# TensorE: the first Chebyshev product on the third transposed activation, and its waits on the hi/lo splits

A Trainium2 kernel in raw Bass, reviewed for correctness before it was run.

## The reference

~~~python
import numpy as np
import jax
import jax.numpy as jnp
def _softmax(x, axis=-1):
    return jax.nn.softmax(x, axis=axis)
def _gelu(x):
    return jax.nn.gelu(x, approximate=True)
def _silu(x):
    return jax.nn.silu(x)
def _sigmoid(x):
    return jax.nn.sigmoid(x)
def _layernorm(x, axis=-1, eps=1e-05):
    m = jnp.mean(x, axis=axis, keepdims=True)
    v = jnp.var(x, axis=axis, keepdims=True)
    return (x - m) / jnp.sqrt(v + eps)
def _scatter_add(tgt, idx, src, axis=0):
    return tgt.at[idx].add(src)
def _segment_sum(src, seg, n):
    return jax.ops.segment_sum(src, seg, n)
kernel_name = 'mk_gnn_ffn_d2_gnn_r32_7d6529'
def setup_inputs(seed: int=0):
    np.random.seed(seed)
    _w = jnp.asarray
    def _rec_inputs():
        import jax
        import jax.numpy as jnp
        _gk = jax.random.key(seed)
        x = 7.22e-05 + 1 * jax.random.normal(jax.random.fold_in(_gk, 1), (512, 512), jnp.float32)
        src = jax.random.randint(jax.random.fold_in(_gk, 2), (16384,), 0, 512, jnp.int32)
        dst = jnp.minimum((512 * jax.random.uniform(jax.random.fold_in(_gk, 3), (16384,)) ** 2.0).astype(jnp.int32), 16383)
        _o = jnp.argsort(dst, stable=True)
        src = src[_o]
        dst = dst[_o]
        edge_attr_16 = -0.000585658 + 0.999949 * jax.random.normal(jax.random.fold_in(_gk, 12), (16384, 16), jnp.float32)
        edge_weight = jax.random.uniform(jax.random.fold_in(_gk, 14), (16384,), jnp.float32, 0.0, 0.999996)
        return (x, src, dst, edge_attr_16, edge_weight)
    x, src, dst, edge_attr_16, edge_weight = _rec_inputs()
    def _L0_gnn_setup():
        import jax, jax.numpy as jnp
        import numpy as np
        B = 32
        N = 512
        HID = 512
        H = 8
        E = 8192
        ED = 16
        key = jax.random.key(seed)
        ks = jax.random.split(key, 12)
        x = jax.random.normal(ks[0], (B * N, HID), jnp.float32)
        batch = jnp.repeat(jnp.arange(B, dtype=jnp.int64), N)
        g = jax.random.randint(ks[1], (E,), 0, B)
        src = g * N + jax.random.randint(ks[2], (E,), 0, N)
        dst = g * N + jax.random.randint(ks[3], (E,), 0, N)
        edge_index = jnp.stack([src, dst]).astype(jnp.int64)
        edge_attr = jax.random.normal(ks[4], (E, ED), jnp.float32)
        s = 1.0 / np.sqrt(HID).astype(np.float32)
        Wq = jax.random.normal(ks[5], (HID, HID), jnp.float32) * s
        Wk = jax.random.normal(ks[6], (HID, HID), jnp.float32) * s
        Wv = jax.random.normal(ks[7], (HID, HID), jnp.float32) * s
        Wo = jax.random.normal(ks[8], (HID, HID), jnp.float32) * s
        We = jax.random.normal(ks[9], (ED, H), jnp.float32) * (1.0 / np.sqrt(ED).astype(np.float32))
        bq = jnp.zeros((HID,), jnp.float32)
        bk = jnp.zeros((HID,), jnp.float32)
        bv = jnp.zeros((HID,), jnp.float32)
        bo = jnp.zeros((HID,), jnp.float32)
        be = jnp.zeros((H,), jnp.float32)
        return dict(x=x, batch=batch, edge_index=edge_index, edge_attr=edge_attr, Wq=Wq, bq=bq, Wk=Wk, bk=bk, Wv=Wv, bv=bv, Wo=Wo, bo=bo, We=We, be=be, num_graphs=B)
    _L0_gnn_all = _L0_gnn_setup()
    _L0_gnn_in = {k: v for k, v in _L0_gnn_all.items() if k in ('Wq', 'bq', 'Wk', 'bk', 'Wv', 'bv', 'Wo', 'bo', 'We', 'be')}
    del _L0_gnn_all
    def _L0_ffn_setup():
        import jax, jax.numpy as jnp
        import numpy as np
        TOP_K = 2
        def quick_gelu(x):
            return x * jax.nn.sigmoid(1.702 * x)
        key = jax.random.key(seed)
        ks = jax.random.split(key, 6)
        B, S, H, I, E = (8, 128, 512, 1024, 8)
        s_h = 1.0 / np.sqrt(H).astype(np.float32)
        s_i = 1.0 / np.sqrt(I).astype(np.float32)
        return {'hidden_states': jax.random.normal(ks[0], (B, S, H), jnp.float32), 'router_w': jax.random.normal(ks[1], (H, E), jnp.float32) * s_h, 'router_b': jnp.zeros((E,), jnp.float32), 'gate_up_proj': jax.random.normal(ks[2], (E, H, 2 * I), jnp.float32) * s_h, 'gate_up_proj_bias': jnp.zeros((E, 2 * I), jnp.float32), 'down_proj': jax.random.normal(ks[3], (E, I, H), jnp.float32) * s_i, 'down_proj_bias': jnp.zeros((E, H), jnp.float32)}
    _L0_ffn_all = _L0_ffn_setup()
    _L0_ffn_in = {k: v for k, v in _L0_ffn_all.items() if k in ('router_w', 'router_b', 'gate_up_proj', 'gate_up_proj_bias', 'down_proj', 'down_proj_bias')}
    del _L0_ffn_all
    def _L1_gnn_setup():
        import jax, jax.numpy as jnp
        import numpy as np
        N, E, D, K = (625, 5000, 512, 5)
        key = jax.random.key(seed)
        ks = jax.random.split(key, 8)
        return {'x': jax.random.normal(ks[0], (N, D), dtype=jnp.float32), 'edge_index': jax.random.randint(ks[1], (2, E), 0, N, dtype=jnp.int64), 'edge_weight': jax.random.uniform(ks[2], (E,), dtype=jnp.float32), 'ln_gamma': jnp.ones((D,), jnp.float32), 'ln_beta': jnp.zeros((D,), jnp.float32), 'cheb_W': jax.random.normal(ks[3], (K, D, D), dtype=jnp.float32) / np.sqrt(D), 'cheb_b': jnp.zeros((D,), jnp.float32), 'lin_W': jax.random.normal(ks[4], (D, D), dtype=jnp.float32) / np.sqrt(D), 'lin_b': jnp.zeros((D,), jnp.float32)}
    _L1_gnn_all = _L1_gnn_setup()
    _L1_gnn_in = {k: v for k, v in _L1_gnn_all.items() if k in ('ln_gamma', 'ln_beta', 'cheb_W', 'cheb_b', 'lin_W', 'lin_b')}
    del _L1_gnn_all
    def _L1_ffn_setup():
        import jax, jax.numpy as jnp
        import numpy as np
        B, S, D, H, E = (4, 64, 512, 1024, 8)
        key = jax.random.key(seed)
        ks = jax.random.split(key, 4)
        x = jax.random.normal(ks[0], (B, S, D), jnp.float32)
        Wr = jax.random.normal(ks[1], (E, D), jnp.float32) * 0.02
        br = jnp.zeros((E,), jnp.float32)
        W1 = jax.random.normal(ks[2], (E, D, H), jnp.float32) * 0.02
        b1 = jnp.zeros((E, H), jnp.float32)
        W2 = jax.random.normal(ks[3], (E, H, D), jnp.float32) * 0.02
        b2 = jnp.zeros((E, D), jnp.float32)
        return {'x': x, 'Wr': Wr, 'br': br, 'W1': W1, 'b1': b1, 'W2': W2, 'b2': b2}
    _L1_ffn_all = _L1_ffn_setup()
    _L1_ffn_in = {k: v for k, v in _L1_ffn_all.items() if k in ('Wr', 'br', 'W1', 'b1', 'W2', 'b2')}
    del _L1_ffn_all
    return {'x': x, 'src': src, 'dst': dst, 'edge_attr_16': edge_attr_16, 'edge_weight': edge_weight, 'L0_gnn_Wq': _L0_gnn_in['Wq'], 'L0_gnn_bq': _L0_gnn_in['bq'], 'L0_gnn_Wk': _L0_gnn_in['Wk'], 'L0_gnn_bk': _L0_gnn_in['bk'], 'L0_gnn_Wv': _L0_gnn_in['Wv'], 'L0_gnn_bv': _L0_gnn_in['bv'], 'L0_gnn_Wo': _L0_gnn_in['Wo'], 'L0_gnn_bo': _L0_gnn_in['bo'], 'L0_gnn_We': _L0_gnn_in['We'], 'L0_gnn_be': _L0_gnn_in['be'], 'L0_ffn_router_w': _L0_ffn_in['router_w'], 'L0_ffn_router_b': _L0_ffn_in['router_b'], 'L0_ffn_gate_up_proj': _L0_ffn_in['gate_up_proj'], 'L0_ffn_gate_up_proj_bias': _L0_ffn_in['gate_up_proj_bias'], 'L0_ffn_down_proj': _L0_ffn_in['down_proj'], 'L0_ffn_down_proj_bias': _L0_ffn_in['down_proj_bias'], 'L1_gnn_ln_gamma': _L1_gnn_in['ln_gamma'], 'L1_gnn_ln_beta': _L1_gnn_in['ln_beta'], 'L1_gnn_cheb_W': _L1_gnn_in['cheb_W'], 'L1_gnn_cheb_b': _L1_gnn_in['cheb_b'], 'L1_gnn_lin_W': _L1_gnn_in['lin_W'], 'L1_gnn_lin_b': _L1_gnn_in['lin_b'], 'L1_ffn_Wr': _L1_ffn_in['Wr'], 'L1_ffn_br': _L1_ffn_in['br'], 'L1_ffn_W1': _L1_ffn_in['W1'], 'L1_ffn_b1': _L1_ffn_in['b1'], 'L1_ffn_W2': _L1_ffn_in['W2'], 'L1_ffn_b2': _L1_ffn_in['b2']}
def reference(x, src, dst, edge_attr_16, edge_weight, L0_gnn_Wq, L0_gnn_bq, L0_gnn_Wk, L0_gnn_bk, L0_gnn_Wv, L0_gnn_bv, L0_gnn_Wo, L0_gnn_bo, L0_gnn_We, L0_gnn_be, L0_ffn_router_w, L0_ffn_router_b, L0_ffn_gate_up_proj, L0_ffn_gate_up_proj_bias, L0_ffn_down_proj, L0_ffn_down_proj_bias, L1_gnn_ln_gamma, L1_gnn_ln_beta, L1_gnn_cheb_W, L1_gnn_cheb_b, L1_gnn_lin_W, L1_gnn_lin_b, L1_ffn_Wr, L1_ffn_br, L1_ffn_W1, L1_ffn_b1, L1_ffn_W2, L1_ffn_b2):
    import jax
    import jax.numpy as jnp
    def _L0_gnn_ref(x, batch, edge_index, edge_attr, Wq, bq, Wk, bk, Wv, bv, Wo, bo, We, be, num_graphs):
        import jax, jax.numpy as jnp
        import numpy as np
        B = 32
        N = 512
        HID = 512
        H = 8
        E = 8192
        ED = 16
        n_total, hid = x.shape
        n = n_total // num_graphs
        hd = hid // H
        scale = 1.0 / jnp.sqrt(jnp.asarray(hd, x.dtype))
        q = (x @ Wq + bq).reshape(num_graphs, n, H, hd)
        k = (x @ Wk + bk).reshape(num_graphs, n, H, hd)
        v = (x @ Wv + bv).reshape(num_graphs, n, H, hd)
        attn = jnp.einsum('bnhd,bmhd->bnmh', q, k) * scale
        eb = edge_attr @ We + be
        b_idx = edge_index[0] // n
        loc_src = edge_index[0] % n
        loc_dst = edge_index[1] % n
        attn = attn.at[b_idx, loc_src, loc_dst].add(eb)
        attn = jax.nn.softmax(attn, axis=2)
        out = jnp.einsum('bnmh,bmhd->bnhd', attn, v).reshape(n_total, hid)
        return out @ Wo + bo
    def _L0_ffn_ref(hidden_states, router_w, router_b, gate_up_proj, gate_up_proj_bias, down_proj, down_proj_bias):
        import jax, jax.numpy as jnp
        import numpy as np
        TOP_K = 2
        def quick_gelu(x):
            return x * jax.nn.sigmoid(1.702 * x)
        B, S, H = hidden_states.shape
        E = router_b.shape[0]
        x = hidden_states.reshape(-1, H)
        T = x.shape[0]
        logits = x @ router_w + router_b
        top_w, sel = jax.lax.top_k(logits, TOP_K)
        top_w = jax.nn.softmax(top_w, axis=-1)
        tok_w = jnp.zeros((T, E), x.dtype).at[jnp.arange(T)[:, None], sel].add(top_w)
        def body(acc, params):
            Wgu, bgu, Wd, bd, w_e = params
            gu = x @ Wgu + bgu
            gate, up = jnp.split(gu, 2, axis=-1)
            act = (up + 1.0) * quick_gelu(gate)
            out = act @ Wd + bd
            return (acc + out * w_e[:, None], None)
        acc0 = jnp.zeros((T, H), x.dtype)
        acc, _ = jax.lax.scan(body, acc0, (gate_up_proj, gate_up_proj_bias, down_proj, down_proj_bias, tok_w.T))
        return acc.reshape(B, S, H)
    def _L1_gnn_ref(x, edge_index, edge_weight, ln_gamma, ln_beta, cheb_W, cheb_b, lin_W, lin_b):
        import jax, jax.numpy as jnp
        import numpy as np
        N, E, D, K = (625, 5000, 512, 5)
        n = x.shape[0]
        mu = jnp.mean(x, axis=-1, keepdims=True)
        var = jnp.mean((x - mu) ** 2, axis=-1, keepdims=True)
        xn = (x - mu) * jax.lax.rsqrt(var + 1e-05) * ln_gamma + ln_beta
        row, col = (edge_index[0], edge_index[1])
        deg = jax.ops.segment_sum(edge_weight, row, num_segments=n)
        dinv = jnp.where(deg > 0, jax.lax.rsqrt(jnp.where(deg > 0, deg, 1.0)), 0.0)
        norm_w = -dinv[row] * edge_weight * dinv[col]
        def prop(h):
            return jax.ops.segment_sum(norm_w[:, None] * h[row], col, num_segments=n)
        Tx0 = xn
        out = jnp.einsum('nd,fd->nf', Tx0, cheb_W[0])
        Tx1 = prop(Tx0)
        out = out + jnp.einsum('nd,fd->nf', Tx1, cheb_W[1])
        for k in range(2, cheb_W.shape[0]):
            Tx2 = 2.0 * prop(Tx1) - Tx0
            out = out + jnp.einsum('nd,fd->nf', Tx2, cheb_W[k])
            Tx0, Tx1 = (Tx1, Tx2)
        out = out + cheb_b
        x_graph = jnp.where(out >= 0, out, 0.01 * out)
        return xn @ lin_W.T + lin_b + x_graph
    def _L1_ffn_ref(x, Wr, br, W1, b1, W2, b2):
        import jax, jax.numpy as jnp
        import numpy as np
        B, S, D, H, E = (4, 64, 512, 1024, 8)
        b, s, d = x.shape
        n = b * s
        e = Wr.shape[0]
        xf = x.reshape(n, d)
        logits = xf @ Wr.T + br
        probs = jax.nn.softmax(logits, axis=-1)
        top2_prob, top2_idx = jax.lax.top_k(probs, 2)
        comb = jnp.zeros((n, e), x.dtype).at[jnp.arange(n)[:, None], top2_idx].add(top2_prob)
        h = jax.nn.gelu(jnp.einsum('nd,edh->enh', xf, W1) + b1[:, None, :], approximate=False)
        o = jnp.einsum('enh,ehd->end', h, W2) + b2[:, None, :]
        y = jnp.einsum('ne,end->nd', comb, o)
        return y.reshape(b, s, d)
    edge_index = jnp.stack([src, dst])
    batch0 = jnp.zeros((512,), jnp.int32)
    x = x + _L0_gnn_ref(_layernorm(x, axis=-1), batch0, edge_index, edge_attr_16, L0_gnn_Wq, L0_gnn_bq, L0_gnn_Wk, L0_gnn_bk, L0_gnn_Wv, L0_gnn_bv, L0_gnn_Wo, L0_gnn_bo, L0_gnn_We, L0_gnn_be, 32)
    x = x + _L0_ffn_ref(_layernorm(x, axis=-1)[None], L0_ffn_router_w, L0_ffn_router_b, L0_ffn_gate_up_proj, L0_ffn_gate_up_proj_bias, L0_ffn_down_proj, L0_ffn_down_proj_bias)[0]
    x = x + _L1_gnn_ref(_layernorm(x, axis=-1), edge_index, edge_weight, L1_gnn_ln_gamma, L1_gnn_ln_beta, L1_gnn_cheb_W, L1_gnn_cheb_b, L1_gnn_lin_W, L1_gnn_lin_b)
    x = x + _L1_ffn_ref(_layernorm(x, axis=-1)[None], L1_ffn_Wr, L1_ffn_br, L1_ffn_W1, L1_ffn_b1, L1_ffn_W2, L1_ffn_b2)[0]
    return x
_drawn_inputs = setup_inputs
def setup_inputs(seed=0):
    import zlib
    import numpy as np
    out = dict(_drawn_inputs(seed))
    spreads = {'L0_gnn_bq': (0.0, 0.1),
     'L0_gnn_bk': (0.0, 0.8),
     'L0_gnn_bv': (0.0, 0.1),
     'L0_gnn_bo': (0.0, 0.1),
     'L0_gnn_be': (0.0, 0.1),
     'L0_ffn_router_b': (0.0, 0.1),
     'L0_ffn_gate_up_proj_bias': (0.0, 0.1),
     'L0_ffn_down_proj_bias': (0.0, 0.1),
     'L1_gnn_ln_gamma': (1.0, 0.2),
     'L1_gnn_ln_beta': (0.0, 0.1),
     'L1_gnn_cheb_b': (0.0, 0.1),
     'L1_gnn_lin_b': (0.0, 0.1),
     'L1_ffn_br': (0.0, 0.8),
     'L1_ffn_b1': (0.0, 0.8),
     'L1_ffn_b2': (0.0, 0.59)}
    factors = {}
    for name, (base, spread) in spreads.items():
        noise = np.random.default_rng([zlib.crc32(name.encode()), seed]).standard_normal(out[name].shape)
        drawn = base * np.exp(spread * noise) if base else spread * noise
        out[name] = jnp.asarray(drawn.astype(out[name].dtype))
    for name, factor in factors.items():
        out[name] = (out[name] * factor).astype(out[name].dtype)
    return out
~~~

## The kernel before

This version passed the check below.

Parts that the change does not touch are left out, as marked.

~~~python
from contextlib import ExitStack
import concourse.bass as bass
from concourse import mybir
from concourse.alu_op_type import AluOpType as ALU
ACT = mybir.ActivationFunctionType
F32 = mybir.dt.float32
F16 = mybir.dt.float16
I32 = mybir.dt.int32
U32 = mybir.dt.uint32
AX_X = mybir.AxisListType.X
P = 128
X_SCALE = 16.0
W_SCALE = 256.0
XW_BACK = 1.0 / (X_SCALE * W_SCALE)
EDGE_SCALE = 4096.0
EB_SCALE = 64.0
LAP_SCALE = 64.0
B_SCALE = 64.0
Y_SCALE = 16.0
LN_EPS = 1e-5
QGELU = 1.702
class Chain:
# ... lines 23 to 31 left out
def build_network(nc, a, out):
    N, D = a["x"].shape
    T = N // P
    K = D // P
    C = a["src"].shape[0] // P
    H, ED = a["WeT"].shape
    HD = D // H
    NG = 32
    GN = N // NG
    GP = P // GN
    NE = a["router_b"].shape[0]
    I0 = a["down"].shape[1]
    I1 = a["W2"].shape[1]
    J = I0 // P
    CAP = (192, 256)
    HALF = 256
    W = 64
    assert I1 == I0 and D == 512 and N == 512 and T == 4 and C % 8 == 0 and GN * H == P
    ctx = ExitStack()
    with ctx:
        def sb(name, shape, dt):
            return ctx.enter_context(nc.sbuf_tensor(name, shape, dt))
        def sem(name):
            return ctx.enter_context(nc.semaphore(name))
        KB = 256
# ... lines 57 to 65 left out
        def view(region, start_kb, n, dt, pattern=None, **sizes):
# ... lines 67 to 70 left out
            return ap.rearrange(pattern, **sizes) if pattern else ap
        xT_hi = view(r_xT, 0, K * N, F16, "p (k n) -> p k n", k=K)
        xT_lo = view(r_xT, 4, K * N, F16, "p (k n) -> p k n", k=K)
        adj = view(r_split, 40, T * N, F32, "p (t n) -> p t n", t=T)
        lap_hi = view(r_lap, 0, T * N, F16, "p (t n) -> p t n", t=T)
        lap_lo = view(r_lap, 4, T * N, F16, "p (t n) -> p t n", t=T)
        attr = view(r_work, 0, C * ED, F32, "p (c d) -> p c d", d=ED)
        EC = 8
        attr_w = [view(r_work, kb, EC * H * ED, F32, "p (c h d) -> p c h d", h=H, d=ED) for kb in (8, 12, 24, 16, 20)]
        AB = len(attr_w)
# ... lines 81 to 104 left out
        GC = 4
        AC = 2
# ... lines 107 to 199 left out
        pb = [ctx.enter_context(nc.psum_tensor(f"pb{i}", [P, 512], F32)) for i in range(8)]
# ... lines 201 to 221 left out
        xf_ready = sem("xf_ready")
        xhi_ready = sem("xhi_ready")
        xlo_ready = sem("xlo_ready")
        qw_hi = sem("qw_hi")
        qw_lo = sem("qw_lo")
# ... lines 227 to 277 left out
        cheb_lo = sem("cheb_lo")
        term_psum = sem("term_psum")
        term_ready = sem("term_ready")
        bhi_ready = sem("bhi_ready")
        blo_ready = sem("blo_ready")
        lin_psum = sem("lin_psum")
        out_done = sem("out_done")
        class Expert:
            def __init__(self, f, all):
# ... lines 287 to 313 left out
                if all:
                    self.share = sem(f"{g}share_step")
                    self.x_hi, self.x_lo = xT_hi, xT_lo
                else:
                    self.x_hi, self.x_lo = xg_hi[f], xg_lo[f]
# ... lines 319 to 346 left out
        ex = [Expert(f, False) for f in range(2)]
        ov = [Expert(f, True) for f in range(2)]
        PAIRS = J // 2
        AHEAD = 2
        LAG = 2
# ... lines 352 to 361 left out
        def overflow(f, eng, body, last=False):
# ... lines 363 to 370 left out
            if not last:
                eng.wait_ge(pass_done, f + 1)
        def cheb_at(m, k, part):
            o = (m * 2 + part) * (K * D) + k * D
            return cheb_all[:, o:o + D]
# ... lines 376 to 457 left out
        def _(pool):
# ... lines 459 to 484 left out
            for i in range(C // EC):
                if i == 3:
                    pool.wait_ge(xhi_ready, K)
                if i >= AB:
                    pool.wait_ge(eb_sum, i - AB + 1)
# ... lines 490 to 496 left out
        def _(act):
# ... lines 498 to 510 left out
            def x_hi(n):
                for k in range(K):
                    act.wait_ge(xt_psum, K * n + k + 1)
                    nc.scalar.activation(xT_hi[:, k, :], pb[4 + k][:, :], ACT.Copy, scale=X_SCALE)\
                        .then_inc(xhi_ready, 1)
            def node_hi(f):
                act.wait_ge(xn_ready, T * (2 if f == 0 else 4))
# ... lines 518 to 564 left out
            with act.Fori(1, C // (2 * GC)) as i:
                for b in range(2):
                    sources(i, b, True)
            act.wait_ge(scatter_psum, 1)
            act.wait_ge(score_psum, T)
# ... lines 570 to 598 left out
            for t in range(T):
                act.wait_ge(lapf_ready, t + 1)
                nc.scalar.activation(lap_hi[:, t, :], lap_f[t], ACT.Copy).then_inc(laphi_ready, 1)
            def expert_step(x, e, w, j, prepare, matrix=False, slot_wait=True):
                b, s = j % 2, e * J + j
                first = isinstance(e, int) and e == 0
# ... lines 605 to 652 left out
            def experts(f):
# ... lines 654 to 657 left out
                for j in range(J):
                    expert_step(x, 0, 0, j, True)
                    if j in (2, 4):
                        spread_read(f, (j - 2) // 2)
                with act.Fori(1, NE - 1) as e:
                    for j in range(J):
                        expert_step(x, e, e, j, True, f == 0)
                for j in range(J):
                    expert_step(x, NE - 1, NE - 1, j, j // 2 + AHEAD < PAIRS)
# ... lines 667 to 693 left out
            for k in range(K):
# ... lines 695 to 697 left out
                act.wait_ge(xf_ready, k + 1)
                nc.scalar.activation(xT_hi[:, k, :], xT_f[k], ACT.Copy).then_inc(xhi_ready, 1)
            act.wait_ge(ex[0].down, NE * J * ex[0].tiles)
            for q in range(AHEAD):
                for half in range(2):
                    weight_hi(ex[1], 0, q, half)
            for i in range(4):
                for t in range(T):
                    act.wait_ge(term_ready, T * i + t + 1)
                    if i >= 1:
                        act.wait_ge(term_psum, T * (i + 1))
                    nc.scalar.activation(bk_hi[:, t, :], bk[i % 2][:, t, :], ACT.Copy,
                                         scale=B_SCALE if i < 3 else B_SCALE / 2).then_inc(bhi_ready, 1)
# ... lines 711 to 718 left out
        def _(dve):
            ch = Chain(dve, dch)
            V = nc.vector
# ... lines 722 to 740 left out
            def x_lo(n):
                for k in range(K):
                    dve.wait_ge(xhi_ready, K * n + k + 1)
                    V.scalar_tensor_tensor(xT_lo[:, k, :], pb[4 + k][:, :], X_SCALE, xT_hi[:, k, :], ALU.mult,
                                           ALU.subtract).then_inc(xlo_ready, 1)
            def node_lo(f):
                for t in range(T):
# ... lines 748 to 794 left out
            EARLY = 4
# ... lines 796 to 845 left out
            def one_hots(i, b, free, windowed):
                if free:
                    dve.wait_ge(hot_used, i * 2 + (b - 1))
                at = bass.ds(i * (2 * GC) + b * GC, GC)
                if windowed:
                    V.tensor_tensor(rel_hot[b], bc(iota_n[:, 0:W], 1, GC), bc(rel_h[:, at], 2, W), ALU.is_equal)\
                        .then_inc(rel_ready, 1)
                for c in range(AC, GC):
                    one = bass.ds(i * (2 * GC) + (b * GC + c), 1)
                    V.tensor_scalar(src_hot[b][:, c, :], iota_n[:, :], src_f[:, one], None, ALU.is_equal)
                if windowed:
                    dve.wait_ge(rel_ready, i * 2 + (b + 1))
                    for dst, w in ((dst_hi, w_h16), (dst_lo, w_l16)):
                        V.tensor_tensor(dst[b][:, :, 0:W], rel_hot[b], bc(w[:, at], 2, W), ALU.mult)
                else:
                    for c in range(GC):
# ... lines 862 to 865 left out
                for s, eb in enumerate((eb_hi, eb_lo)):
                    last = V.tensor_tensor(ebd[b][:, :, s, :].rearrange("p c (g h) -> p c g h", h=H),
                                           bc(dl_hot[:, at, :], 3, H), bc(eb[:, at, :], 2, GN), ALU.mult)
                last.then_inc(hot_ready, 1)
            def all_one_hots(windowed):
                one_hots(0, 0, False, windowed)
                one_hots(0, 1, False, windowed)
                with dve.Fori(1, C // (2 * GC)) as i:
                    one_hots(i, 0, True, windowed)
                    one_hots(i, 1, True, windowed)
            dve.wait_ge(score_psum, T)
            dve.wait_ge(base_ready, 1)
            narrow = dve.value_load(flag_i[0:1, 0:1], min_val=0, max_val=1)
            with dve.If(narrow):
                all_one_hots(True)
            with dve.Else():
                all_one_hots(False)
# ... lines 883 to 1066 left out
            def experts(f):
# ... lines 1068 to 1072 left out
                for j in range(J):
                    expert_step(x, 0, 0, j, True)
                    if j == 0:
                        turned(f)
# ... lines 1077 to 1083 left out
                with dve.Fori(1, NE - 1) as e:
                    for j in range(J):
                        expert_step(x, e, e, j, True, f == 0)
                for j in range(J):
                    expert_step(x, NE - 1, NE - 1, j, j // 2 + AHEAD < PAIRS)
# ... lines 1089 to 1101 left out
            def rest(f):
                x = ov[f]
                def body(e, w):
# ... lines 1105 to 1120 left out
                    V.tensor_copy(settled[:, bass.ds(e + 16 * f, 1)], rank_e[:, 0:1])
                overflow(f, dve, body, last=True)
                V.memset(settled[:, 16 * f:16 * f + 1], 0.0).then_inc(pass_done, 1)
            prime(0)
            experts(0)
            rest(0)
            layernorm(2, xn, again=True)
            for k in range(K):
                dve.wait_ge(xhi_ready, 2 * K + k + 1)
                V.tensor_tensor(xT_lo[:, k, :], xT_f[k], xT_hi[:, k, :], ALU.subtract).then_inc(xlo_ready, 1)
            for q in range(AHEAD):
                for half in range(2):
                    weight_lo(ex[1], 0, q, half)
            def term(i, t):
                dve.wait_ge(term_psum, T * i + t + 1)
                p = pb[4 * (i % 2) + t][:, :]
                if i < 2:
# ... lines 1138 to 1163 left out
            for t in range(T):
                dve.wait_ge(lin_psum, t + 1)
                (ch.add if t < T - 1 else ch.link)(V.scalar_tensor_tensor(
                    x_sb[:, t, :], pb[4 + t][:, :], XW_BACK, x_sb[:, t, :], ALU.mult, ALU.add))
# ... lines 1168 to 1184 left out
        def _(pe):
            MM = nc.tensor.matmul
            def mm3(o, sh, sl, mh, ml, start, stop):
                MM(o, sh, mh, start=start, stop=False)
                MM(o, sh, ml, start=False, stop=False)
                return MM(o, sl, mh, start=False, stop=stop)
            def transpose_x(n):
                for k in range(K):
# ... lines 1193 to 1196 left out
                    last.then_inc(xt_psum, 1)
            def x_split(n):
                pe.wait_ge(xhi_ready, K * (n + 1))
                pe.wait_ge(xlo_ready, K * (n + 1))
            pe.wait_ge(tables, 9)
            transpose_x(0)
# ... lines 1203 to 1206 left out
            nc.tensor.transpose(pb[1][0:1, P:P + C], span[:, 2:3], ident[:, :]).then_inc(edge_cols, 1)
            x_split(0)
            for m in range(2):
                pe.wait_ge(qw_hi, m + 1)
# ... lines 1211 to 1218 left out
                for c in range(K):
                    for k in range(K):
                        at = slice(c * P, (c + 1) * P)
                        last = mm3(pb[4 * (1 - m) + c][:, :], qkvo_hi[m][:, k, at], qkvo_lo[m][:, k, at],
                                   xT_hi[:, k, :], xT_lo[:, k, :], k == 0, k == K - 1)
                    last.then_inc(qk_psum, 1)
            pe.wait_ge(qw_hi, 3)
            pe.wait_ge(qw_lo, 3)
            for t in range(T):
                pe.wait_ge(qk_ready, K + t + 1)
                at = slice(t * P, (t + 1) * P)
                for k in range(K):
                    last = mm3(pb[t][:, :], xT_hi[:, k, at], xT_lo[:, k, at], qkvo_hi[2][:, k, :],
                               qkvo_lo[2][:, k, :], k == 0, k == K - 1)
                last.then_inc(v_psum, 1)
            pe.wait_ge(qk_ready, 2 * K)
            for t in range(T):
                if t >= 2:
                    pe.wait_ge(score_read, 2 * (t - 1))
                at = slice(t * P, (t + 1) * P)
                for h in range(H):
                    r = slice(HD * (h % 2), HD * (h % 2) + HD)
                    o = pb[4 + 2 * (t % 2) + h % 2][:, (h // 2) * P:(h // 2 + 1) * P]
                    last = MM(o, qT[r, h // 2, at], kT[r, h // 2, at], start=True, stop=True)
                last.then_inc(score_psum, 1)
            def scatter(i, b, windowed, firsts):
                pe.wait_ge(hot_ready, i * 2 + (b + 1))
                pe.wait_ge(hot_act, i * (2 * AC) + (b + 1) * AC)
                for c in range(GC):
                    if windowed:
                        cols, n = bass.ds(firsts[b * GC + c], W), W
                    else:
                        cols, n = slice(0, N), N
                    for t in range(T):
                        w = src_hot[b][:, c, t * P:(t + 1) * P]
                        MM(pb[t][:, cols], w, dst_hi[b][:, c, 0:n], start=False, stop=False, skip_group_check=True)
                        MM(pb[t][:, cols], w, dst_lo[b][:, c, 0:n], start=False, stop=False, skip_group_check=True)
                        last = MM(pb[4 + t // 2][:, 256 * (t % 2):256 * (t % 2) + 256], w,
                                  ebd[b][:, c, :, :].rearrange("p s q -> p (s q)"), start=False, stop=False,
                                  skip_group_check=True)
                last.then_inc(hot_used, 1)
            def all_scatter(windowed):
# ... lines 1261 to 1270 left out
            for t in range(T + 2):
                MM(pb[t][:, :], zeros[:, :], iota_n[:, :], start=True, stop=False, skip_group_check=True)
            narrow = pe.value_load(flag_i[0:1, 0:1], min_val=0, max_val=1)
            with pe.If(narrow):
                all_scatter(True)
            with pe.Else():
                all_scatter(False)
            for t in range(T + 2):
                last = MM(pb[t][:, :], zeros[:, :], iota_n[:, :], start=False, stop=True, skip_group_check=True)
            last.then_inc(scatter_psum, 1)
            def transpose_prob(t):
                pe.wait_ge(prob_ready, t + 1)
                if t >= 2:
                    pe.wait_ge(probT_ready, 2 * (t - 1))
                for h in range(H):
                    o = pb[(6 if t % 2 == 0 else 4) + h // 4][:, (h % 4) * P:(h % 4 + 1) * P]
                    last = nc.tensor.transpose(o, prob[t % 2][:, h, :, :].rearrange("p j k -> p (j k)"), ident[:, :])
                last.then_inc(probT_psum, 1)
            def attend(t):
                pe.wait_ge(probT_ready, 2 * (t + 1))
                if t < 2:
                    pe.wait_ge(adj_ready, T)
                else:
                    pe.wait_ge(ohi_ready, t - 1)
                    pe.wait_ge(olo_ready, t - 1)
                for h in range(H):
                    o = pb[t % 2][HD * (h % 2):HD * (h % 2) + HD, (h // 2) * P:(h // 2 + 1) * P]
                    last = MM(o, v_sb[:, t, h * HD:(h + 1) * HD], probT[t % 2][:, h, :], start=True, stop=True)
                last.then_inc(o_psum, 1)
            def project(t):
                pe.wait_ge(ohi_ready, t + 1)
                pe.wait_ge(olo_ready, t + 1)
                if t >= 2:
                    pe.wait_ge(x1_ready, t - 1)
                for k in range(K):
                    last = mm3(pb[2 + t % 2][:, :], oT_hi[t % 2][:, k, :], oT_lo[t % 2][:, k, :], qkvo_hi[3][:, k, :],
                               qkvo_lo[3][:, k, :], k == 0, k == K - 1)
                last.then_inc(proj_psum, 1)
            pe.wait_ge(qw_lo, 4)
            for t in range(T + 2):
                if t < T:
                    transpose_prob(t)
                if 1 <= t <= T:
                    attend(t - 1)
                if t >= 2:
                    project(t - 2)
            for t in range(T):
                pe.wait_ge(diag_ready, t + 1)
                MM(pb[1][:, t * P:(t + 1) * P], ones[:, :], diag[:, t, :], start=True, stop=True)\
                    .then_inc(dinv_psum, 1)
            def route(f):
                pe.wait_ge(rt_split_lo, 2)
                for t in range(T):
                    at = slice(t * P, (t + 1) * P)
                    for k in range(K):
                        last = mm3(pb[2][:, t * NE:(t + 1) * NE], xT_hi[:, k, at], xT_lo[:, k, at], rt_hi[f][:, k, :],
                                   rt_lo[f][:, k, :], k == 0, k == K - 1)
                last.then_inc(rt_psum, 1)
            def positions(f):
                pe.wait_ge(comb_ready, f + 1)
                for t in range(T):
                    o = pb[3][:, t * NE:(t + 1) * NE]
                    MM(o, before_me[:, :], chosen[:, t, :], start=True, stop=t == 0)
                    for s in range(t):
                        MM(o, ones_h[:, :], chosen[:, s, :], start=False, stop=s == t - 1)
                for t in range(T):
                    last = MM(pb[3][0:1, T * NE:(T + 1) * NE], ones_h[:, 0:1], chosen[:, t, :], start=t == 0,
                              stop=t == T - 1)
                last.then_inc(place_psum, 1)
            def gather(x, e):
                pe.wait_ge(x.slot_ready, e + 1)
                for part, src in enumerate((xn_hi, xn_lo)):
                    for k in range(K):
                        for t in range(T):
                            o = HALF * (k % 2)
                            last = MM(pb[4 + 2 * part + k // 2][:, o:o + x.cols], src[:, t, k * P:(k + 1) * P],
                                      to_slot[x.f][:, t, :], start=t == 0, stop=t == T - 1)
                        if k % 2 == 1:
                            last.then_inc(x.xg_psum, 1)
            def bring_back(x, e):
                pe.wait_ge(x.node_ready, e + 1)
                pe.wait_ge(x.yhi, (e + 1) * x.tiles)
                pe.wait_ge(x.ylo, (e + 1) * x.tiles)
                for t in range(T):
                    for s in range(x.tiles):
                        r = x.rows(s)
                        for y in (y_hi, y_lo):
                            last = MM(pb[4 + t][:, :], to_node[0:r, s, t * P:(t + 1) * P], y[0:r, s, :],
                                      start=s == 0 and y is y_hi, stop=s == x.tiles - 1 and y is y_lo)
                    last.then_inc(x.back_psum, 1)
            def into_hidden(x, e, j):
                b, s = j % 2, e * J + j
                first = isinstance(e, int) and e == 0
                if j % 2 == 0:
                    n = e * PAIRS + j // 2
                    pe.wait_ge(x.whi, n * 2 + 2)
                    pe.wait_ge(x.wlo, n * 2 + 2)
                if not (first and j < 2):
                    if x.f == 0:
                        pe.wait_ge(x.up, s - 1)
                        pe.wait_ge(x.gated, s - 1)
                    else:
                        pe.wait_ge(x.act, s - 1)
                if not x.all and j == 0:
                    pe.wait_ge(x.xghi, 2 * e + 2)
                    pe.wait_ge(x.xglo, 2 * e + 2)
                wh, wl = x.hi(j // 2), x.lo(j // 2)
                for part in range(x.parts):
                    for k in range(K):
                        last = mm3(x.hid_bank(part, b), x.hid_w(wh, part, k, b), x.hid_w(wl, part, k, b),
                                   x.x_hi[:, k, :], x.x_lo[:, k, :], k == 0, k == K - 1)
                last.then_inc(x.hid_psum, 1)
            def out_of_hidden(x, e, j):
                s = e * J + j
                pe.wait_ge(x.ahi, s + 1)
                pe.wait_ge(x.alo, s + 1)
                if j == 0 and not (isinstance(e, int) and e == 0):
                    if x.all:
                        pe.wait_ge(x.o_read, e * T)
                    else:
                        pe.wait_ge(x.yhi, e * x.tiles)
                        pe.wait_ge(x.ylo, e * x.tiles)
                wh, wl = x.out_w(x.hi(j // 2), j % 2), x.out_w(x.lo(j // 2), j % 2)
                for t in range(x.tiles):
                    at = slice(t * P, t * P + x.rows(t))
                    last = mm3(x.out_bank(t), x.ah_b[j % 4][:, at], x.al_b[j % 4][:, at], wh, wl, j == 0, j == J - 1)
                    last.then_inc(x.down, 1)
            def turn(f):
                for bank, src in ((4, place), (5, comb)):
                    for t in range(T):
                        last = nc.tensor.transpose(pb[bank][0:NE, t * P:(t + 1) * P], src[:, t, :], ident[:, :])
                last.then_inc(turned_psum, 1)
            def biases(f):
                pe.wait_ge(turned_ready, f + 1)
                for t in range(T):
                    MM(pb[4 + t][:, :], combT[:, t * P:(t + 1) * P], b_out[f][:, :], start=True, stop=True)\
                        .then_inc(bout_psum, 1)
            def spread(f, half):
                if half == 0:
                    pe.wait_ge(bout_added, T * (f + 1))
                else:
                    pe.wait_ge(spread_act, 4 * f + 2)
                    pe.wait_ge(spread_dve, 4 * f + 2)
                for i in range(4):
                    last = MM(pb[4 + i][:, :], sel[:, 4 * half + i, :], posT, start=True, stop=True)
                last.then_inc(spread_psum, 1)
            def experts(f):
                x = ex[f]
                def step(e, j):
                    into_hidden(x, e, j)
                    if isinstance(e, int) and e == 0:
                        if j == 0:
                            turn(f)
                        if j == 1:
                            biases(f)
                        if j in (2, 4):
                            spread(f, (j - 2) // 2)
                    elif j == 2:
                        bring_back(x, e - 1)
                    if j == J - 1 and not (isinstance(e, int) and e == NE - 1):
                        if isinstance(e, int):
                            pe.wait_ge(spread_act, 4 * (f + 1))
                            pe.wait_ge(spread_dve, 4 * (f + 1))
                        else:
                            pe.wait_ge(x.o_read, e * T)
                        gather(x, e + 1)
                    if j == 0 and not (isinstance(e, int) and e == 0):
                        out_of_hidden(x, e - 1, J - 1)
                    if j >= LAG:
                        out_of_hidden(x, e, j - LAG)
                    if j == J - 1:
                        out_of_hidden(x, e, j - 1)
                pe.wait_ge(xnhi_ready, T * (f + 1))
                pe.wait_ge(xnlo_ready, T * (f + 1))
                gather(x, 0)
                if f == 0:
                    pe.wait_ge(lapf_ready, T)
                for j in range(J):
                    step(0, j)
                with pe.Fori(1, NE - 1) as e:
                    for j in range(J):
                        step(e, j)
                for j in range(J):
                    step(NE - 1, j)
                out_of_hidden(x, NE - 1, J - 1)
                pe.wait_ge(x.o_read, (NE - 1) * T)
                bring_back(x, NE - 1)
            def prime(f):
                x = ov[f]
                pe.sem_inc(x.hid_psum, J)
                pe.sem_inc(x.down, J * T)
            def rest(f):
                x = ov[f]
                def body(e, w):
                    pe.wait_ge(ex[f].o_read, T * NE)
                    for j in range(J):
                        into_hidden(x, e, j)
                        if j >= LAG:
                            out_of_hidden(x, e, j - LAG)
                    for j in range(J - LAG, J):
                        out_of_hidden(x, e, j)
                overflow(f, pe, body)
            transpose_x(1)
            x_split(1)
            pe.wait_ge(x1_ready, T)
            route(0)
            positions(0)
            prime(0)
            experts(0)
            rest(0)
            transpose_x(2)
            x_split(2)
            pe.wait_ge(laplo_ready, T)
            def through(m, bank, stop):
                for t in range(T):
                    at = slice(t * P, (t + 1) * P)
                    for k in range(K):
                        last = mm3(pb[bank + t][:, :], xT_hi[:, k, at], xT_lo[:, k, at], cheb_at(m, k, 0),
                                   cheb_at(m, k, 1), k == 0, stop and k == K - 1)
                    if stop:
                        last.then_inc(term_psum if m == T else lin_psum, 1)
            def propagate(i, bank):
                pe.wait_ge(bhi_ready, T * i)
                pe.wait_ge(blo_ready, T * i)
                for t in range(T):
                    at = slice(t * P, (t + 1) * P)
                    for r in range(T):
                        last = mm3(pb[bank + t][:, :], lap_hi[:, r, at], lap_lo[:, r, at], bk_hi[:, r, :],
                                   bk_lo[:, r, :], False, r == T - 1)
                    last.then_inc(term_psum, 1)
            through(4, 0, True)
            for i in range(1, 5):
                bank = 4 * (i % 2)
                if i >= 2:
                    pe.wait_ge(term_ready, T * (i - 1))
                through(4 - i, bank, False)
                propagate(i, bank)
            pe.wait_ge(term_ready, 4 * T)
            through(5, 4, True)
            transpose_x(3)
            x_split(3)
            route(1)
            positions(1)
            prime(1)
            experts(1)
            rest(1)
_OUT = ("out", (512, 512))
def kernel(**inputs):
    import numpy as _np
    import concourse.bacc as _bacc
    from concourse import mybir as _mybir
    from concourse.bass_utils import run_bass_kernel_spmd as _run
    g = {k: _np.asarray(v) for k, v in inputs.items()}
    laid = {
        "x": g["x"], "src": g["src"], "dst": g["dst"], "edge_weight": g["edge_weight"],
        "attr": g["edge_attr_16"].reshape(-1, 128, 16).transpose(1, 0, 2),
        "Wq": g["L0_gnn_Wq"], "bq": g["L0_gnn_bq"], "Wk": g["L0_gnn_Wk"], "bk": g["L0_gnn_bk"],
        "Wv": g["L0_gnn_Wv"], "bv": g["L0_gnn_bv"], "Wo": g["L0_gnn_Wo"], "bo": g["L0_gnn_bo"],
        "WeT": g["L0_gnn_We"].T, "be": g["L0_gnn_be"],
        "router_w": g["L0_ffn_router_w"], "router_b": g["L0_ffn_router_b"],
        "gate_up": g["L0_ffn_gate_up_proj"], "gate_up_bias": g["L0_ffn_gate_up_proj_bias"],
        "down": g["L0_ffn_down_proj"], "down_bias": g["L0_ffn_down_proj_bias"],
        "gamma": g["L1_gnn_ln_gamma"], "beta": g["L1_gnn_ln_beta"],
        "cheb_lin": _np.concatenate([g["L1_gnn_cheb_W"].transpose(0, 2, 1), g["L1_gnn_lin_W"].T[None]]),
        "cheb_b": g["L1_gnn_cheb_b"], "lin_b": g["L1_gnn_lin_b"],
        "WrT": g["L1_ffn_Wr"].T, "br": g["L1_ffn_br"],
        "W1": g["L1_ffn_W1"], "b1": g["L1_ffn_b1"], "W2": g["L1_ffn_W2"], "b2": g["L1_ffn_b2"],
    }
    nc = _bacc.Bacc("TRN2", target_bir_lowering=False, num_devices=1)
    arrays, aps = {}, {}
    for name, v in laid.items():
        v = _np.ascontiguousarray(v)
        arrays[f"in_{name}"] = v
        aps[name] = nc.dram_tensor(f"in_{name}", v.shape, _mybir.dt.from_np(v.dtype), kind="ExternalInput").ap()
    out = nc.dram_tensor(_OUT[0], _OUT[1], _mybir.dt.float32, kind="ExternalOutput").ap()
    build_network(nc, aps, out)
    r = _run(nc, [arrays], core_ids=[0])
    return r.results[0][_OUT[0]]
~~~

## The change

The product of the normalised activations with the highest Chebyshev matrix used to start only after all K blocks of `xT_hi` and `xT_lo` had been split. The new loop puts k outermost. TensorE takes each block as soon as ScalarE and VectorE deliver it, and accumulates into four output banks `pb[0]` to `pb[3]` side by side. The waits on the split therefore overlap with matmuls. `through` keeps only the cases that leave a group open or finish the linear layer, so its increment becomes `lin_psum` alone.

~~~diff
--- before.py
+++ after.py
@@ -1478,18 +1478,17 @@
             prime(0)
             experts(0)
             rest(0)
             transpose_x(2)
-            x_split(2)
             pe.wait_ge(laplo_ready, T)
             def through(m, bank, stop):
                 for t in range(T):
                     at = slice(t * P, (t + 1) * P)
                     for k in range(K):
                         last = mm3(pb[bank + t][:, :], xT_hi[:, k, at], xT_lo[:, k, at], cheb_at(m, k, 0),
                                    cheb_at(m, k, 1), k == 0, stop and k == K - 1)
                     if stop:
-                        last.then_inc(term_psum if m == T else lin_psum, 1)
+                        last.then_inc(lin_psum, 1)
             def propagate(i, bank):
                 pe.wait_ge(bhi_ready, T * i)
                 pe.wait_ge(blo_ready, T * i)
                 for t in range(T):
@@ -1497,9 +1496,17 @@
                     for r in range(T):
                         last = mm3(pb[bank + t][:, :], lap_hi[:, r, at], lap_lo[:, r, at], bk_hi[:, r, :],
                                    bk_lo[:, r, :], False, r == T - 1)
                     last.then_inc(term_psum, 1)
-            through(4, 0, True)
+            for k in range(K):
+                pe.wait_ge(xhi_ready, 2 * K + k + 1)
+                pe.wait_ge(xlo_ready, 2 * K + k + 1)
+                for t in range(T):
+                    at = slice(t * P, (t + 1) * P)
+                    last = mm3(pb[t][:, :], xT_hi[:, k, at], xT_lo[:, k, at], cheb_at(4, k, 0), cheb_at(4, k, 1),
+                               k == 0, k == K - 1)
+                    if k == K - 1:
+                        last.then_inc(term_psum, 1)
             for i in range(1, 5):
                 bank = 4 * (i % 2)
                 if i >= 2:
                     pe.wait_ge(term_ready, T * (i - 1))
~~~

## The check

The check is the build for the chip, then a run in the instruction-level simulator with its race detector on. The run must end, and the outputs must be finite and agree with the reference within bounds. The ways it can end:

A. it passes
B. a data race: two accesses to the same memory (SBUF, PSUM or DRAM) that nothing orders, a PSUM bank conflict among them
C. a semaphore race: a wait that different increments can meet, or an increment or clear that is not ordered with a wait and can change what the wait sees
D. deadlock or hang: instructions wait on each other for ever, whether the build finds the cycle, the simulator stops, or the run times out
E. NaN or inf turns up in an output or on the way
F. wrong values: finite, but they differ from the reference by more than the check allows
G. a read of memory that was never written or still holds another tile's data, or an access out of bounds
H. the build refuses the kernel: no space, an operand or instruction that the hardware rules do not allow, or a check of the builder such as low-precision accumulation
I. the chip stops the program with an error

## The review, before the run

Only TensorE's program changes, and its only weakened wait is `x_split(2)`. The question is what that wait protected and whether the per-block waits still protect it. Here K = T = 4.

**Split counters.** `xhi_ready` gains K increments per round, so it stands at 8 after rounds 0 and 1. Round 2 raises it to 9, 10, 11 and 12, in k order, all from ScalarE. `xlo_ready` does the same from VectorE, whose loop already waits on `2 * K + k + 1`. The new waits use that same value. At k = 3 both reach 12, which equals the old `x_split(2)`, so all later code sees the old ordering.

**xT_hi and xT_lo.** While TensorE reads block k, ScalarE or VectorE may write block k+1. The view is `p (k n) -> p k n`, so the blocks are disjoint bytes. VectorE already reads `xT_hi[:, k, :]` while ScalarE moves on. The next overwrite is round 3, whose transposes follow `through(5, 4, True)` in TensorE's order.

**Chebyshev weights.** TensorE has no wait of its own on these. The calls with `matrix` set (`f == 0`) sit in the `Fori(1, NE - 1)` loops of `experts(0)` on ScalarE and VectorE. That is six trips for six matrices. Both loops precede the round-2 split on their engine, so count 9 already comes after every weight write. This is the place of least trust, because the bodies are not shown and the order is implicit.

**Banks 0 to 3, earlier users.** The `experts(0)` and `rest(0)` reads on ScalarE and VectorE also precede their first round-2 split instruction. Waiting for 9 on both counters covers those reads as well as 12 did.

**Banks 0 to 3 against concurrent work.** TensorE now writes them while later blocks are still being split. Those splits involve `xT_f`, `xT_hi`, `xT_lo` and the transposes in `pb[4 + k]`, which are other banks. The weight preparation that follows could already overlap this product before the change.

**Banks 4 to 7.** `through(3, 4, False)` overwrites them next. By then the k = 3 waits have passed, so every transpose has been consumed.

**Accumulation.** Four groups are open at once, one per 2 KiB bank. The Trainium skill's PSUM page says a starting matmul clears the written bits of its own bank only, so `k == 0` in one bank cannot disturb another. Each bank gets 12 matmuls: the first starts and the third matmul of k = 3 stops. Four simultaneously open groups already exist through `through(4 - i, bank, False)` followed by `propagate`, with no `skip_group_check`.

**term_psum.** The increment sits on the last matmul at k = 3, for t = 0 to 3 in order, giving 1 to 4. VectorE's `dve.wait_ge(term_psum, T * i + t + 1)` for i = 0 reads `pb[t]` only after that bank is finished, while TensorE is in a different bank. `propagate` adds 4 on each of four trips, for the same total of 20. ScalarE's `T * (i + 1)` waits are unchanged.

**lin_psum.** The only remaining `stop=True` call is `through(5, 4, True)`, which incremented `lin_psum` before as well, giving 4. The calls with m = 3, 2, 1, 0 pass `False`.

**Deadlock.** No producer changes. TensorE issues all of `transpose_x(2)` before the loop, and each new wait is no stronger than the old one. ScalarE and VectorE need nothing from the new product to finish the splits.

**Operands and numerics.** Stationary, moving and weight slices are those of `through` with m = 4 and bank 0. Each bank still accumulates k in ascending order with the same three partial products, so the sums should be identical.

**Python scope.** The new `k`, `t`, `at` and `last` are rebound in the engine function, and the nested functions bind their own.

Every suspicion closes. What remains is unseen code that might finish something between the first and last split.

A 94%, B 3%, C 0.5%, D 0.5%, E 0.3%, F 0.7%, G 0.4%, H 0.5%, I 0.1%

Forecast: A.

## The result

The version passed the check.

## Which parts matter

Each of these was run through the same check:

- the change without its part at lines 1482 to 1482 (from `x_split(2)`) of the kernel before: passed the check
- the change without its part at lines 1491 to 1491 (from `last.then_inc(term_psum if m == T else lin_psum, 1)`) of the kernel before: passed the check
- the change without its part at lines 1501 to 1501 (from `through(4, 0, True)`) of the kernel before: failed with a data race ("RaceCondition: Single-core race (core 0) / WRITE(r_xT) without proper synchronization with prior op READ(r_xT) which is PE instruction #4284, but this WRITE is only synchronized with PE instructions through #4270. / Prior Instruction I-6938 :  PE Matmult out=[dt.float32@pb0_set:[[512, 128], [1, 512]]] in=[dt.float16@r_gnn_set+18432:[[24576, 128], [1, 512]], dt.float16@r_xT_set:[[4096, 128], [1, 128]]] start_tensor_calc=False stop_tensor_calc=False tile_size=(128, 128) tile_position=(0, 0) ")

## Why

**The wait on each block of the split.** The old program waited for all of round 2 with `x_split(2)`. The new loop waits `2 * K + k + 1` on both `xhi_ready` and `xlo_ready`, which is 9, 10, 11, 12 with K = 4. Rounds 0 and 1 leave both counters at 8, so the k-th wait cannot be met before block k is split. At k = 3 both stand at 12, the value `x_split(2)` asked for, so everything after the loop is ordered as before.

The run that kept `through(4, 0, True)` but lacked both the loop and `x_split(2)` shows that a wait on the split is needed here. Its race is a write to `r_xT` against a TensorE read.

The read can be identified by counting. Its moving operand is at `r_gnn_set+18432`, and `cheb_at(4, 0, 1)` gives (4 * 2 + 1) * 2048 = 18432, if `cheb_all` begins at the start of that region. Its output is `pb0` and its stationary operand lies at offset 0 of `r_xT`, so it reads `xT_hi[:, 0, 0:128]` with k = 0 and t = 0. The message marks it as not starting a group, so it is the second matmul of `mm3`. TensorE had read the block with nothing to order the split's write against it.

That variant also sent the first product's four increments to `lin_psum` instead of `term_psum`. The race was reported first, so the run says nothing about that second defect.

Waiting for `2 * K + k` instead would leave the first wait at 8, already met, and open the same unordered read at k = 0 (not run).

**The old wait is redundant.** The version that keeps `x_split(2)` in front of the new loop also passed. The loop's four waits end at the same counts, so removing the old one takes away no final ordering.

**The increments.** Term 0 needs four increments of `term_psum`, because VectorE waits `T * i + t + 1`. They sit on the last matmul of each bank, under `if k == K - 1`, so each bank is finished before its count rises. Incrementing at every k would give 16 and release VectorE after the first partial sum (not run).

In `through`, the choice between the two semaphores no longer matters. The only call left with `stop` true is `through(5, 4, True)`, where m is not T. The version that kept the old line passed, as this predicts.

**Four open groups.** With k outermost, `pb[0]` to `pb[3]` accumulate at the same time. By the skill's PSUM page, a starting matmul clears the written bits of its own bank in the quadrants it writes, so `k == 0` in one bank leaves the others alone. Every bank still adds k in ascending order with the same three products. Groups open at once in one bank and the same quadrants, each with its own start, would lose partial sums in this order (not run).

**Earlier users of banks 0 to 3 and of the weights.** The experts' work stands before the round-2 split in VectorE's program and is taken to stand there in ScalarE's, whose calls are among the lines left out. A count of 9 therefore comes after it in program order, as 12 did. The race detector accepted the full version, but the lines that write `cheb_all` are left out, so their ordering was not read directly.

**Not settled.** No run drops only one of the two waits per block, and none measures whether the overlap saves time.

## On a chip

The pass does not show that the earlier start saves time on a chip, because no timing is printed. The weights and the earlier bank readers are ordered before the product by a count from a later instruction of the same engine, as far as the code shown goes; no chip run tests that order.

## The review in hindsight

The forecast was right. The deciding step was "Split counters": it put the counters at 8 after two rounds, gave each block its own value from 9 to 12, and saw that the last wait equals `x_split(2)`. The failing variant shows that a wait is needed, since without any the first block is read with no order against its write; it does not test the counts themselves.

The check of `lin_psum`, that the only call left with `stop=True` is `through(5, 4, True)`, agrees with the version that kept the old conditional and passed.

The doubt named as least trusted, the order of the Chebyshev weights, rested on program order around left-out bodies. The pass is consistent with that order, but no variant tested it separately.

## What to carry to other kernels

When one wait for a whole tensor becomes a wait per block, check that each block's count cannot be met before that block has been written in that round, and that the last count equals the old one. List what else the old wait ordered, such as bank readers and weights, and see that the first smaller count still covers it. Where the loop order changes so that several accumulation groups are open at once, give each its own PSUM bank and put the increment on the matmul that finishes that bank.
